# A change to a kernel

A Trainium2 kernel in Tile for eight cores. Each change is traced through the code before it is run; then its result is given, and at the end why.

## The inputs

From the reference program:

~~~python
kernel_name = 'mk_adj_resnorm_d2_adj_512_10e2f9'
_drawn_inputs = setup_float32
def setup_float32(seed: int = 0):
    np.random.seed(seed)
    _w = jnp.asarray
    def _rec_inputs():
        import jax
        import jax.numpy as jnp
        _gk = jax.random.key(0)
        x = -0.0005207 + 1.001 * jax.random.normal(jax.random.fold_in(_gk, 1), (16, 1024, 512), jnp.float32)
        _w = (1.0 + jnp.arange(1024, dtype=jnp.float32)) ** -0.5
        _w = _w / _w.mean()
        _pij = jnp.clip(0.015625 * _w[:, None] * _w[None, :], 0.0, 1.0)
        _a = jax.random.uniform(jax.random.fold_in(_gk, 2), (16, 1024, 1024)) < _pij
        _a = jnp.logical_or(_a, jnp.eye(1024, dtype=bool))
        _af = _a.astype(jnp.float32)
        adj = _af
        return x, adj
    x, adj = _rec_inputs()
    def _L0_gnn_setup():
        import jax, jax.numpy as jnp
        import numpy as np
        N = 4096
        F_IN = 512
        UNITS = 64
        HEADS = 8
        NEG_BIG = -10000000000.0
        key = jax.random.key(0)
        ks = jax.random.split(key, 7)
        X = jax.random.normal(ks[0], (1, N, F_IN), dtype=jnp.float32)
        A = (jax.random.uniform(ks[1], (1, N, N)) < 0.008).astype(jnp.float32)
        A = jnp.maximum(A, jnp.eye(N, dtype=jnp.float32)[None])
        glorot = lambda k, shp: jax.random.uniform(k, shp, jnp.float32, -1.0, 1.0) * jnp.sqrt(6.0 / (shp[-2] + shp[-1]))
        W = glorot(ks[2], (HEADS, F_IN, UNITS))
        b = jnp.zeros((HEADS, UNITS), dtype=jnp.float32)
        a_self = glorot(ks[3], (HEADS, UNITS, 1))[..., 0]
        a_neigh = glorot(ks[4], (HEADS, UNITS, 1))[..., 0]
        return {'X': X, 'A': A, 'W': W, 'b': b, 'a_self': a_self, 'a_neigh': a_neigh}
    _L0_gnn_all = _L0_gnn_setup()
    _L0_gnn_in = {k: v for k, v in _L0_gnn_all.items() if k in ('W', 'b', 'a_self', 'a_neigh', )}
    del _L0_gnn_all
    def _L1_gnn_setup():
        import jax, jax.numpy as jnp
        import numpy as np
        EPS = 1e-06
        key = jax.random.key(0)
        k1, k2, k3 = jax.random.split(key, 3)
        B, N, F, O = (8, 4096, 512, 512)
        x = jax.random.normal(k1, (B, N, F), dtype=jnp.float32)
        adj = jax.random.uniform(k2, (B, N, N), dtype=jnp.float32)
        W = jax.random.normal(k3, (O, 2 * F), dtype=jnp.float32) * (1.0 / np.sqrt(2 * F))
        return {'x': x, 'adj': adj, 'W': W}
    _L1_gnn_all = _L1_gnn_setup()
    _L1_gnn_in = {k: v for k, v in _L1_gnn_all.items() if k in ('W', )}
    del _L1_gnn_all
    return {
        "x": x,
        "adj": adj,
        "L0_gnn_W": _L0_gnn_in["W"],
        "L0_gnn_b": _L0_gnn_in["b"],
        "L0_gnn_a_self": _L0_gnn_in["a_self"],
        "L0_gnn_a_neigh": _L0_gnn_in["a_neigh"],
        "L1_gnn_W": _L1_gnn_in["W"],
    }
def setup_float32(seed=0):
    import zlib
    import numpy as np
    out = dict(_drawn_inputs(seed))
    spreads = {'L0_gnn_b': (0.0, 0.1)}
    factors = {}
    for name, (base, spread) in spreads.items():
        noise = np.random.default_rng([zlib.crc32(name.encode()), seed]).standard_normal(out[name].shape)
        drawn = base * np.exp(spread * noise) if base else spread * noise
        out[name] = jnp.asarray(drawn.astype(out[name].dtype))
    for name, factor in factors.items():
        out[name] = (out[name] * factor).astype(out[name].dtype)
    return out
def setup_inputs():
    return {k: jnp.asarray(v).astype(jnp.bfloat16) for k, v in setup_float32(0).items()}
~~~

## The kernel

This version passes the check below.

~~~python
from concourse import mybir, bass
from concourse.libnrt import PhysicalAddress, get_dma_mask_from_physical, logical_to_physical_core_id
from concourse.masks import make_identity
bf16 = mybir.dt.bfloat16
f32 = mybir.dt.float32
ALU = mybir.AluOpType
AF = mybir.ActivationFunctionType
ENG = mybir.EngineType
N, F, H, U = 1024, 512, 8, 64
NT, KT = N // 128, F // 128
NG = 2
TYPES = {0: "DMDMDMDM", 1: "DMDMDMDM"}
POOL = {"D": (0,), "M": (0, 1)}
ORDER = {"D": (1, 2, 3, 0), "M": (2, 3, 0, 1)}
TBUFS = {"D": 5, "M": 7}
BOUND = 50.0
def heads_of(g, kinds):
    return [h for h in range(H) if TYPES[g][h] in kinds]
def merge(main, side, start=0.0, end=1.0):
    n, m = len(main), len(side)
    k = 0
    for i, c in enumerate(main):
        c()
        due = m if end <= start else int(m * min(1.0, max(0.0, ((i + 1) / n - start) / (end - start))) + 1e-9)
        while k < due:
            side[k]()
            k += 1
    while k < m:
        side[k]()
        k += 1
def input_shard_spec():
    c = ("core_a", "core_b", "hbm")
    return {"x": (c, None, None), "adj": (c, None, None)}
def order_after(tc, later, earlier):
    tc.add_manual_dep(later.ins, earlier.ins.name,
                      mybir.DependencyInfo(mybir.DependencyClass.NoSync, mybir.DependencyReason.DATA),
                      reason="first matmul of the bank clears it")
def kernel(tc, ins, outs):
    nc = tc.nc
    x_d, adj_d, out = ins["x"], ins["adj"], outs[0]
    W0_d, b_d, as_d, an_d, W1_d = (ins["L0_gnn_W"], ins["L0_gnn_b"], ins["L0_gnn_a_self"], ins["L0_gnn_a_neigh"],
                                   ins["L1_gnn_W"])
    V, S, G, T_ = nc.vector, nc.scalar, nc.gpsimd, nc.tensor
    recv = nc.dram_tensor("recv", [7, NG * NT, 128, F], bf16)
    r_dram = nc.dram_tensor("r_rows", [NG, H, N], bf16)
    n_dram = nc.dram_tensor("n_rows", [NG, H, N], f32)
    with (
        tc.sbuf_pool(name="const", bufs=1) as cp,
        tc.sbuf_pool(name="big", bufs=1) as bp,
        tc.sbuf_pool(name="work", bufs=2) as wp,
        tc.sbuf_pool(name="small", bufs=4) as sp,
        tc.psum_pool(name="pg", bufs=4) as pg,
        tc.psum_pool(name="po", bufs=4) as po,
    ):
        ident = cp.tile([128, 128], bf16, name="ident")
        make_identity(nc, ident[:])
        ones = cp.tile([128, 128], bf16, name="ones")
        G.memset(ones[:], 1.0)
        eps_t = cp.tile([128, 1], f32, name="eps")
        G.memset(eps_t[:], 1e-5)
        brow = cp.tile([1, H * U], bf16, name="brow")
        a_s = cp.tile([128, 4], bf16, name="a_s")
        a_n = cp.tile([128, 4], bf16, name="a_n")
        ablk = cp.tile([128, 72], bf16, name="ablk")
        W0 = cp.tile([128, KT, H, U], bf16, name="W0")
        x_t = [bp.tile([128, NT, F], bf16, name="x%d" % g) for g in range(NG)]
        def load_x(g, eng):
            for q in range(2):
                eng.dma_start(out=x_t[g][:, 4 * q:4 * q + 4, :],
                              in_=x_d[g, 512 * q:512 * q + 512, :].rearrange("(t p) f -> p t f", p=128))
        a_nat = {}
        def load_a(g, eng):
            for ib in range(NT):
                a_nat[g, ib] = wp.tile([128, N], bf16, name="anat", bufs=10)
                eng.dma_start(out=a_nat[g, ib][:], in_=adj_d[g, ib * 128:ib * 128 + 128, :])
        for kt in range(KT):
            nc.sync.dma_start(out=W0[:, kt, :, :],
                                in_=W0_d[:, kt * 128:kt * 128 + 128, :].rearrange("h p u -> p h u"))
        nc.gpsimd.dma_start(out=a_s[:], in_=as_d[:, :].rearrange("(a b) u -> (b u) a", b=2))
        nc.gpsimd.dma_start(out=a_n[:], in_=an_d[:, :].rearrange("(a b) u -> (b u) a", b=2))
        nc.gpsimd.dma_start(out=brow[:], in_=b_d[:, :].rearrange("(o h) u -> o (h u)", o=1))
        load_x(0, nc.sync)
        load_x(1, nc.sync)
        load_a(0, nc.sync)
        W1n = [wp.tile([128, 2, 2 * F], bf16, name="TD", bufs=5) for _ in range(2)]
        for q in range(2):
            nc.sync.dma_start(out=W1n[q][:],
                              in_=W1_d[256 * q:256 * q + 256, :].rearrange("(t p) f -> p t f", p=128))
        G.memset(ablk[:], 0.0)
        for b in range(2):
            G.tensor_copy(out=ablk[64 * b:64 * b + 64, b:b + 55:18], in_=a_s[64 * b:64 * b + 64, :])
            G.tensor_copy(out=ablk[64 * b:64 * b + 64, 8 + b:8 + b + 55:18], in_=a_n[64 * b:64 * b + 64, :])
        Wa = cp.tile([128, KT, 16], bf16, name="Wa")
        Wl = cp.tile([128, KT, 16], bf16, name="Wl")
        def make_wa():
            W0T = wp.tile([128, 4, F], bf16, name="TD", bufs=5)
            for hp in range(4):
                ps = pg.tile([128, F], bf16, name="g")
                for kt in range(KT):
                    T_.transpose(ps[:, kt * 128:kt * 128 + 128], W0[:, kt, 2 * hp:2 * hp + 2, :], ident[:])
                (S.copy if hp % 2 else V.tensor_copy)(out=W0T[:, hp, :], in_=ps[:])
            ps = pg.tile([128, KT, 16], f32, name="g")
            first = None
            for kt in range(KT):
                for hp in range(4):
                    mm = T_.matmul(ps[:, kt, :], lhsT=W0T[:, hp, kt * 128:kt * 128 + 128],
                                   rhs=ablk[:, 16 * hp:16 * hp + 16], start=first is None, stop=kt == 3 and hp == 3)
                    if first is not None:
                        order_after(tc, mm, first)
                    first = mm
            V.tensor_copy(out=Wa[:], in_=ps[:])
            V.tensor_tensor(out=Wl[:], in0=ps[:], in1=Wa[:], op=ALU.subtract)
        xT, w_, iw_, vv_, r_, AT, fv, R_ = {}, {}, {}, {}, {}, {}, {}, {}
        top = cp.tile([128, NG], f32, name="top")
        def x_transpose(g):
            xT[g] = bp.tile([128, KT, N], bf16, name="xT", bufs=2)
            for q in range(4):
                ps = pg.tile([128, KT, 256], bf16, name="g")
                for it in range(2):
                    for kt in range(KT):
                        T_.transpose(ps[:, kt, it * 128:it * 128 + 128],
                                     x_t[g][:, 2 * q + it, kt * 128:kt * 128 + 128], ident[:])
                (S.copy if q % 2 else V.tensor_copy)(out=xT[g][:, :, 256 * q:256 * q + 256], in_=ps[:])
        def scalars(g):
            ps = pg.tile([128, NT, 16], f32, name="g")
            prev = None
            for it in range(NT):
                for kt in range(KT):
                    mm = T_.matmul(ps[:, it, :], lhsT=xT[g][:, kt, it * 128:it * 128 + 128], rhs=Wa[:, kt, :],
                                   start=prev is None, stop=it == NT - 1 and kt == KT - 1)
                    if prev is not None:
                        order_after(tc, mm, prev)
                    prev = mm
            V.tensor_reduce(out=top[:, g:g + 1], in_=ps[:], axis=mybir.AxisListType.XY, op=ALU.max,
                            apply_absolute_value=True)
            sc = cp.tile([128, NT, 16], f32, name="sc%d" % g)
            V.tensor_scalar(out=sc[:], in0=ps[:], scalar1=BOUND, scalar2=-BOUND, op0=ALU.min, op1=ALU.max)
            r_[g] = cp.tile([128, NT, H], bf16, name="r%d" % g)
            w_[g] = cp.tile([128, NT, H], f32, name="w%d" % g)
            iw_[g] = cp.tile([128, NT, H], f32, name="iw%d" % g)
            vv_[g] = cp.tile([128, NT, H], f32, name="vv%d" % g)
            S.activation(out=r_[g][:], in_=sc[:, :, 0:8], func=AF.Exp, scale=-0.8)
            S.activation(out=w_[g][:], in_=sc[:, :, 8:16], func=AF.Exp, scale=0.8)
            S.activation(out=iw_[g][:], in_=sc[:, :, 8:16], func=AF.Exp, scale=-0.8)
            S.activation(out=vv_[g][:], in_=sc[:, :, 8:16], func=AF.Exp, scale=0.2)
            for h in range(H):
                pass
            V.tensor_tensor(out=vv_[g][:, :, 1:8:2], in0=vv_[g][:, :, 1:8:2], in1=w_[g][:, :, 1:8:2], op=ALU.mult)
        def r_rows(g):
            rr = wp.tile([H, N], bf16, name="rr", bufs=1)
            ps = pg.tile([H, N], bf16, name="g")
            for it in range(NT):
                T_.transpose(ps[:, it * 128:it * 128 + 128], r_[g][:, it, :], ident[:])
            S.copy(out=rr[:], in_=ps[:])
            nc.sync.dma_start(out=r_dram[g], in_=rr[:])
        def load_r(g):
            for h in range(H):
                if TYPES[g][h] != "P":
                    R_[g, h] = wp.tile([128, N], bf16, name="R", bufs=8)
                    nc.sync.dma_start(out=R_[g, h][:], in_=r_dram[g, h:h + 1, :].broadcast_to([128, N]))
        def exact_attention(g):
            sn = cp.tile([128, NT, 16], f32, name="sn")
            fh = cp.tile([128, NT, U], bf16, name="fh")
            with tc.For_i(0, NT, 1) as it:
                ps = pg.tile([128, 16], f32, name="g")
                for kt in range(KT):
                    for Wp in (Wa, Wl):
                        T_.matmul(ps[:], lhsT=xT[g][:, kt, bass.ds(it * 128, 128)], rhs=Wp[:, kt, :],
                                  start=kt == 0 and Wp is Wa, stop=kt == KT - 1 and Wp is Wl)
                V.tensor_copy(out=sn[:, bass.ds(it, 1), :], in_=ps[:].unsqueeze(1))
            for h in range(H):
                nc.sync.dma_start(out=n_dram[g, h].rearrange("(t p) -> p t", p=128), in_=sn[:, :, 8 + h])
            with tc.For_i(0, H, 1) as h:
                with tc.For_i(0, NT, 1) as jt:
                    ps = pg.tile([128, U], f32, name="g")
                    T_.matmul(ps[:], lhsT=ones[0:1, :], rhs=brow[:, bass.ds(h * U, U)], start=True, stop=False)
                    for kt in range(KT):
                        T_.matmul(ps[:], lhsT=xT[g][:, kt, bass.ds(jt * 128, 128)], rhs=W0[:, kt, bass.ds(h, 1), :],
                                  start=False, stop=kt == KT - 1)
                    V.tensor_copy(out=fh[:, bass.ds(jt, 1), :], in_=ps[:].unsqueeze(1))
                nb = wp.tile([128, N], f32, name="TM", bufs=7)
                nc.sync.dma_start(out=nb[:], in_=n_dram[g, bass.ds(h, 1), :].broadcast_to([128, N]))
                with tc.For_i(0, NT, 1) as it:
                    am = wp.tile([128, N], bf16, name="TM", bufs=7)
                    nc.sync.dma_start(out=am[:], in_=adj_d[g, bass.ds(it * 128, 128), :])
                    e = wp.tile([128, N], f32, name="TM", bufs=7)
                    mk = wp.tile([128, N], f32, name="TM", bufs=7)
                    p = wp.tile([128, N], bf16, name="diag")
                    pT = wp.tile([128, NT, 128], bf16, name="diag")
                    one = sp.tile([128, 4], f32, name="one")
                    V.tensor_copy(out=one[:, 0:1].unsqueeze(2), in_=sn[:, bass.ds(it, 1), bass.ds(h, 1)])
                    S.activation(out=e[:], in_=nb[:], func=AF.Identity, bias=one[:, 0:1])
                    V.scalar_tensor_tensor(out=e[:], in0=e[:], scalar=0.2, in1=e[:], op0=ALU.mult, op1=ALU.max)
                    V.tensor_scalar(out=mk[:], in0=am[:], scalar1=1e10, scalar2=-1e10, op0=ALU.mult, op1=ALU.add)
                    V.tensor_tensor(out=e[:], in0=e[:], in1=mk[:], op=ALU.add)
                    V.tensor_reduce(out=one[:, 1:2], in_=e[:], axis=mybir.AxisListType.X, op=ALU.max, negate=True)
                    S.activation(out=p[:], in_=e[:], func=AF.Exp, bias=one[:, 1:2], accum_out=one[:, 2:3])
                    V.reciprocal(out=one[:, 3:4], in_=one[:, 2:3])
                    ps = pg.tile([128, NT, 128], bf16, name="g")
                    for jt in range(NT):
                        T_.transpose(ps[:, jt, :], p[:, jt * 128:jt * 128 + 128], ident[:])
                    V.tensor_copy(out=pT[:], in_=ps[:])
                    ps = pg.tile([128, U], f32, name="g")
                    for jt in range(NT):
                        T_.matmul(ps[:], lhsT=pT[:, jt, :], rhs=fh[:, jt, :], start=jt == 0, stop=jt == NT - 1)
                    hb = sp.tile([128, 1, U], bf16, name="hx", bufs=1)
                    V.tensor_scalar(out=hb[:, 0, :], in0=ps[:], scalar1=one[:, 3:4], scalar2=0.0, op0=ALU.mult,
                                    op1=ALU.max)
                    xs = x_t[g][:, bass.ds(it, 1), bass.ds(h * U, U)]
                    V.tensor_tensor(out=xs, in0=xs, in1=hb[:], op=ALU.add)
        cnt = cp.tile([1, 1], mybir.dt.int32, name="cnt")
        def count_bad():
            bad = cp.tile([128, NG], bf16, name="bad")
            V.tensor_scalar(out=bad[:], in0=top[:], scalar1=BOUND, scalar2=None, op0=ALU.is_gt)
            ps = pg.tile([1, NG], f32, name="g")
            T_.matmul(ps[:], lhsT=ones[:, 0:1], rhs=bad[:], start=True, stop=True)
            tot = cp.tile([1, 1], f32, name="tot")
            V.tensor_reduce(out=tot[:], in_=ps[:], axis=mybir.AxisListType.X, op=ALU.add)
            V.tensor_copy(out=cnt[:], in_=tot[:])
        def guard():
            val = nc.values_load(cnt[0:1, 0:1], min_val=0, max_val=128 * NG)
            with tc.If(val > 0):
                for g in range(NG):
                    exact_attention(g)
                for g in range(NG):
                    V.memset(xT[g][:], 0.0)
                V.memset(brow[:], 0.0)
                V.memset(fv[0][:, :, :, 0:U], 0.0)
        def at_chunks(g):
            AT[g] = bp.tile([128, NT, N], bf16, name="AT%d" % g)
            def tr(ib):
                ps = pg.tile([128, NT, 128], bf16, name="g")
                for jt in range(NT):
                    T_.transpose(ps[:, jt, :], a_nat[g, ib][:, jt * 128:jt * 128 + 128], ident[:])
                (V.tensor_copy if g == 0 and ib % 2 else S.copy)(out=AT[g][:, :, ib * 128:ib * 128 + 128], in_=ps[:])
            return [lambda ib=ib: tr(ib) for ib in range(NT)]
        def feat_chunks(g):
            fv[g] = bp.tile([128, NT, H, U + 1], bf16, name="fv", bufs=2)
            def one(jt):
                V.tensor_copy(out=fv[g][:, jt, :, U:U + 1], in_=vv_[g][:, jt, :].unsqueeze(2))
                ps = pg.tile([128, H, U], f32, name="g")
                T_.matmul(ps[:], lhsT=ones[0:1, :], rhs=brow[:], start=True, stop=False)
                for kt in range(KT):
                    T_.matmul(ps[:], lhsT=xT[g][:, kt, jt * 128:jt * 128 + 128], rhs=W0[:, kt, :, :], start=False,
                              stop=kt == KT - 1)
                V.tensor_tensor(out=fv[g][:, jt, :, 0:U], in0=ps[:],
                                in1=vv_[g][:, jt, :].unsqueeze(2).broadcast_to([128, H, U]), op=ALU.mult)
            return [lambda jt=jt: one(jt) for jt in range(NT)]
        rdeg, deg, uT = {}, {}, {}
        def head_chunks(g, h):
            kind = TYPES[g][h]
            st = {}
            def acc(it, lhsT, rhs, stop):
                b = it // 4
                mm = T_.matmul(st["O"][b][:, it % 4, 0:rhs.shape[-1]], lhsT=lhsT, rhs=rhs, start=b not in st,
                               stop=stop and it % 4 == 3)
                if b in st:
                    order_after(tc, mm, st[b])
                st[b] = mm
            st["T"] = {}
            def make(q):
                Tt = st["T"][q] = wp.tile([128, 2, N], bf16, name="T" + kind, bufs=TBUFS[kind])
                for e in range(2):
                    jt = 2 * q + e
                    if kind == "M":
                        S.activation(out=Tt[:, e, :], in_=R_[g, h][:], func=AF.Relu, bias=-1.0,
                                     scale=iw_[g][:, jt, h:h + 1])
                    else:
                        V.tensor_scalar(out=Tt[:, e, :], in0=R_[g, h][:], scalar1=w_[g][:, jt, h:h + 1],
                                        scalar2=None, op0=ALU.max)
                eng = G if q in POOL[kind] else V
                eng.tensor_tensor(out=Tt[:], in0=Tt[:], in1=AT[g][:, 2 * q:2 * q + 2, :], op=ALU.mult)
            def use(n):
                q = ORDER[kind][n]
                if n == 0:
                    st["O"] = [po.tile([128, 4, U + 1], f32, name="O") for _ in range(2)]
                Tt = st["T"].pop(q)
                for e in range(2):
                    jt = 2 * q + e
                    for it in range(NT):
                        sl = slice(it * 128, it * 128 + 128)
                        if kind != "D":
                            acc(it, AT[g][:, jt, sl], fv[g][:, jt, h, :], False)
                        acc(it, Tt[:, e, sl], fv[g][:, jt, h, :], n == 3 and e == 1)
                if n == 3:
                    O = st["O"]
                    rec = sp.tile([128, NT], f32, name="rec")
                    hb = sp.tile([128, NT, U], bf16, name="hb", bufs=2)
                    for b in range(2):
                        bs = slice(4 * b, 4 * b + 4)
                        V.reciprocal(out=rec[:, bs].unsqueeze(2), in_=O[b][:, :, 64:65])
                        V.scalar_tensor_tensor(out=hb[:, bs, :], in0=O[b][:, :, 0:64], scalar=0.0,
                                               in1=rec[:, bs].unsqueeze(2).broadcast_to([128, 4, U]),
                                               op0=ALU.max, op1=ALU.mult)
                        xs = x_t[g][:, bs, h * U:h * U + U]
                        V.tensor_tensor(out=xs, in0=xs, in1=hb[:, bs, :], op=ALU.add)
            return [lambda q=q: make(q) for q in range(4)], [lambda n=n: use(n) for n in range(4)]
        def degrees(g):
            deg[g] = cp.tile([128, NT], f32, name="deg%d" % g)
            rdeg[g] = cp.tile([128, NT], f32, name="rdeg%d" % g)
            ps = pg.tile([128, NT], f32, name="g")
            prev = None
            for it in range(NT):
                for jt in range(NT):
                    mm = T_.matmul(ps[:, it:it + 1], lhsT=AT[g][:, jt, it * 128:it * 128 + 128], rhs=ones[:, 0:1],
                                   start=prev is None, stop=it == NT - 1 and jt == NT - 1)
                    if prev is not None:
                        order_after(tc, mm, prev)
                    prev = mm
            V.tensor_scalar(out=deg[g][:], in0=ps[:], scalar1=1e-6, scalar2=None, op0=ALU.max)
            V.reciprocal(out=rdeg[g][:], in_=deg[g][:])
        def u_transpose(g, kt):
            if kt == 0:
                uT[g] = bp.tile([128, KT, N], bf16, name="xT", bufs=2)
            ps = pg.tile([128, N], bf16, name="g")
            for it in range(NT):
                T_.transpose(ps[:, it * 128:it * 128 + 128], x_t[g][:, it, kt * 128:kt * 128 + 128], ident[:])
            S.copy(out=uT[g][:, kt, :], in_=ps[:])
        def att_chunks():
            heads = [[head_chunks(g, h) for h in (2 * k, 2 * k + 1)] for g in range(NG) for k in range(KT)]
            chunks = [[], []]
            chunks[0] = list(heads[0][1][0])
            chunks[0].insert(2, heads[0][0][0][0])
            late = None
            for n, (D, M) in enumerate(heads):
                g = n // KT
                for q in range(4):
                    if q < 3:
                        chunks[g].append(D[0][q + 1])
                    elif n + 1 < len(heads):
                        chunks[g].append(heads[n + 1][0][0][0])
                    if n + 1 < len(heads):
                        chunks[g].append(heads[n + 1][1][0][q])
                    chunks[g].append(D[1][q])
                    chunks[g].append(M[1][q])
                    if q == 1 and late:
                        chunks[g].append(late)
                        late = None
                late = lambda g=g, kt=n % KT: u_transpose(g, kt)
                if n % KT == KT - 1:
                    chunks[g].append(late)
                    late = None
            return chunks
        W1T = cp.tile([128, 8, F], bf16, name="W1T")
        def centre_w1():
            sums = cp.tile([128, 8], f32, name="w1s")
            junk = sp.tile([128, F], bf16, name="tt", bufs=3)
            for q in range(2):
                for t in range(2):
                    for hf in range(2):
                        c = 4 * q + 2 * t + hf
                        S.activation(out=junk[:], in_=W1n[q][:, t, hf * F:hf * F + F], func=AF.Copy,
                                     accum_out=sums[:, c:c + 1])
            V.tensor_scalar(out=sums[:], in0=sums[:], scalar1=1.0 / F, scalar2=None, op0=ALU.mult)
            for q in range(2):
                for t in range(2):
                    for hf in range(2):
                        c = 4 * q + 2 * t + hf
                        wsl = W1n[q][:, t, hf * F:hf * F + F]
                        V.tensor_scalar(out=wsl, in0=wsl, scalar1=sums[:, c:c + 1], scalar2=None, op0=ALU.subtract)
        def w1_transpose(q):
            for kt in (2 * q, 2 * q + 1):
                ps = pg.tile([128, F], bf16, name="g")
                for ob in range(4):
                    T_.transpose(ps[:, ob * 128:ob * 128 + 128], W1n[ob // 2][:, ob % 2, kt * 128:kt * 128 + 128], ident[:])
                S.copy(out=W1T[:, kt, :], in_=ps[:])
        def layer1_chunks(g, ot):
            st = {"t1": {}}
            def stats(b):
                if b == 0:
                    st["mv"] = sp.tile([128, NT, 2], f32, name="mv0", bufs=1)
                    for n in ("rs", "sd", "dr", "q", "e1"):
                        st[n] = sp.tile([128, NT], f32, name=n + "0", bufs=1)
                mv = st["mv"]
                bs = slice(4 * b, 4 * b + 4)
                for it in range(4 * b, 4 * b + 4):
                    bt = sp.tile([128, 6], f32, name="st")
                    V.bn_stats(out=bt[:], in_=x_t[g][:, it, :])
                    V.bn_aggr(out=mv[:, it, :], in_=bt[:])
                sd, rs, dr, q, e1 = (st[n][:, bs] for n in ("sd", "rs", "dr", "q", "e1"))
                S.activation(out=sd.unsqueeze(2), in_=mv[:, bs, 1:2], func=AF.Sqrt, bias=eps_t[:])
                V.reciprocal(out=rs, in_=sd)
                V.tensor_tensor(out=dr, in0=deg[g][:, bs], in1=rs, op=ALU.mult)
                V.tensor_tensor(out=q, in0=rdeg[g][:, bs], in1=sd, op=ALU.mult)
                V.tensor_scalar(out=e1.unsqueeze(2), in0=mv[:, bs, 1:2], scalar1=1e-5, scalar2=1e-5, op0=ALU.add,
                                op1=ALU.mult)
                if b == 1:
                    st["y"] = bp.tile([128, NT, F], bf16, name="fv", bufs=2)
            def proj(t, off):
                ps = pg.tile([128, F], f32, name="g")
                for kt in range(KT):
                    T_.matmul(ps[:], lhsT=uT[g][:, kt, t * 128:t * 128 + 128], rhs=W1T[:, off + kt, :],
                              start=kt == 0, stop=kt == KT - 1)
                return ps
            def ymm(jt):
                S.activation(out=st["y"][:, jt, :], in_=proj(jt, KT)[:], func=AF.Copy, scale=st["rs"][:, jt:jt + 1])
            def z1mm(it):
                st["t1"][it] = sp.tile([128, F], bf16, name="t1", bufs=4)
                S.activation(out=st["t1"][it][:], in_=proj(it, 0)[:], func=AF.Copy, scale=st["dr"][:, it:it + 1])
            def zmm(it):
                sl = slice(it * 128, it * 128 + 128)
                ps = pg.tile([128, F], f32, name="g")
                T_.matmul(ps[:], lhsT=ident[:], rhs=st["t1"][it][:], start=True, stop=False)
                for jt in range(NT):
                    T_.matmul(ps[:], lhsT=AT[g][:, jt, sl], rhs=st["y"][:, jt, :], start=False, stop=jt == NT - 1)
                tt = sp.tile([128, F], bf16, name="tt", bufs=3)
                S.activation(out=tt[:], in_=ps[:], func=AF.Relu, scale=st["q"][:, it:it + 1])
                V.tensor_tensor(out=tt[:], in0=tt[:], in1=x_t[g][:, it, :], op=ALU.add)
                bt = sp.tile([128, 6], f32, name="st")
                mv = sp.tile([128, 2], f32, name="mv1")
                V.bn_stats(out=bt[:], in_=tt[:])
                V.bn_aggr(out=mv[:], in_=bt[:])
                rs = sp.tile([128, 1], f32, name="rs1")
                S.activation(out=rs[:], in_=mv[:, 1:2], func=AF.Sqrt, bias=st["e1"][:, it:it + 1])
                V.reciprocal(out=rs[:], in_=rs[:])
                V.tensor_scalar(out=ot[it][:, :], in0=tt[:], scalar1=mv[:, 0:1], scalar2=rs[:], op0=ALU.subtract,
                                op1=ALU.mult)
            z1 = [lambda t=t: z1mm(t) for t in range(NT)]
            z2 = [lambda t=t: zmm(t) for t in range(NT)]
            mixed = z1[:4] + [c for t in range(4) for c in (z2[t], z1[t + 4])] + z2[4:]
            return [lambda: stats(0), lambda: stats(1)] + [lambda t=t: ymm(t) for t in range(NT)] + mixed
        ot = {0: [wp.tile([128, F], bf16, name="ot%d" % i, bufs=1) for i in range(NT)]}
        at0 = at_chunks(0)
        with tc.manual_schedule(engines={ENG.PE, ENG.Activation, ENG.DVE}):
            warm = wp.tile([128, F], bf16, name="rr", bufs=1)
            V.memset(warm[:], 0.0)
            ps = pg.tile([128, F], f32, name="g")
            for _ in range(11):
                T_.matmul(ps[:], lhsT=warm[:, 0:128], rhs=warm[:], start=True, stop=True)
            make_wa()
            x_transpose(0)
            scalars(0)
            f0 = feat_chunks(0)
            f0[0]()
            r_rows(0)
            f0[1]()
            x_transpose(1)
            scalars(1)
            f0[2]()
            r_rows(1)
            count_bad()
            for c in f0[3:4] + at0[:4]:
                c()
        tc.no_sync_barrier()
        guard()
        load_r(0)
        for c in f0[4:5] + at0[4:6] + f0[5:6] + at0[6:] + f0[6:] + [centre_w1]:
            c()
        load_a(1, nc.sync)
        load_r(1)
        att = att_chunks()
        merge(att[0], feat_chunks(1) + [lambda: degrees(0)] + [lambda q=q: w1_transpose(q) for q in range(4)]
              + at_chunks(1) + [lambda: degrees(1)], 0.0, 0.7)
        merge(att[1], layer1_chunks(0, ot[0]), 0.0, 0.75)
        ot1 = [wp.tile([128, 4, F], bf16, name="TD", bufs=5) for _ in range(2)]
        ot[1] = [ot1[i // 4][:, i % 4, :] for i in range(NT)]
        for c in layer1_chunks(1, ot[1]):
            c()
        send(tc, nc, out, recv, ot)
def send(tc, nc, out, recv, ot):
    npc = NG * NT
    tiles = [ot[g][t] for g in range(NG) for t in range(NT)]
    with tc.collective(replica_groups=[list(range(8))], shared_outs=[recv[:, :, :, :]], sems=npc // 2) as cc:
        for arm in tc.SwitchCoreId([ENG.Pool, ENG.SP], n=256):
            r = arm.logical % 8
            base = arm.logical - r
            me = int(arm) % 128
            dst = logical_to_physical_core_id(base, arm.node_id_4, trn_type="TRN2")
            if r:
                pa = PhysicalAddress.from_phys(dst, node_id=arm.node_id_4)
                mask = get_dma_mask_from_physical(me, dst)
                for i in range(npc):
                    cc.remote_dma(recv[r - 1, i], tiles[i][:, :], remote_sem=cc.sems[i // 2], pid=pa.pnc,
                                  routing_id=pa.rid, dma_engine_mask=mask)
            else:
                cc.wait_entry_barrier(synchronizes=[recv[:, :, :, :]])
                n = 0
                for k in range(1, 8):
                    src = logical_to_physical_core_id(base + k, arm.node_id_4, trn_type="TRN2")
                    n += bin(get_dma_mask_from_physical(src, dst)).count("1")
                for i in range(0, npc, 2):
                    for t in (i, i + 1):
                        nc.sync.dma_start(out=out[t // 8, (t % 8) * 128:(t % 8) * 128 + 128, :], in_=tiles[t][:, :])
                    cc.wait_inc(cc.sems[i // 2], 2 * n, acquire=[recv[:, i:i + 2]])
                    for t in (i, i + 1):
                        nc.sync.dma_start(out=out[2 + t // 8:16:2, (t % 8) * 128:(t % 8) * 128 + 128, :],
                                          in_=recv[:, t])
~~~

## The check

Each version is built for the chip and then run in the instruction-level simulator with its race detector on. The run must end, and the outputs must be finite and agree with the reference within bounds. A version can fail by a data race, a semaphore race, a deadlock, NaN or inf, wrong values, a read of memory that it has not written, or a refusal by the build. The simulator fills memory that was never written with NaN and refuses most reads of bytes that still belong to an earlier tile. Tile gives a tile its slot at its first write; tiles of one tag take their slots in the order in which the code first writes them, while other ready work may be reordered; a deadlock over slots is found when the kernel is built.

## Change 1, to the kernel above

~~~diff
--- before.py
+++ after.py
@@ -80,8 +80,8 @@
         nc.gpsimd.dma_start(out=a_n[:], in_=an_d[:, :].rearrange("(a b) u -> (b u) a", b=2))
         nc.gpsimd.dma_start(out=brow[:], in_=b_d[:, :].rearrange("(o h) u -> o (h u)", o=1))
         load_x(0, nc.sync)
+        load_a(0, nc.sync)
         load_x(1, nc.sync)
-        load_a(0, nc.sync)
         W1n = [wp.tile([128, 2, 2 * F], bf16, name="TD", bufs=5) for _ in range(2)]
         for q in range(2):
             nc.sync.dma_start(out=W1n[q][:],
@@ -183,18 +183,18 @@
                 with tc.For_i(0, NT, 1) as it:
                     am = wp.tile([128, N], bf16, name="TM", bufs=7)
                     nc.sync.dma_start(out=am[:], in_=adj_d[g, bass.ds(it * 128, 128), :])
-                    e = wp.tile([128, N], f32, name="TM", bufs=7)
-                    mk = wp.tile([128, N], f32, name="TM", bufs=7)
+                    both = bp.tile([128, 2, N], f32, name="fv", bufs=2)
+                    e, mk = both[:, 0, :], both[:, 1, :]
                     p = wp.tile([128, N], bf16, name="diag")
                     pT = wp.tile([128, NT, 128], bf16, name="diag")
                     one = sp.tile([128, 4], f32, name="one")
                     V.tensor_copy(out=one[:, 0:1].unsqueeze(2), in_=sn[:, bass.ds(it, 1), bass.ds(h, 1)])
-                    S.activation(out=e[:], in_=nb[:], func=AF.Identity, bias=one[:, 0:1])
-                    V.scalar_tensor_tensor(out=e[:], in0=e[:], scalar=0.2, in1=e[:], op0=ALU.mult, op1=ALU.max)
-                    V.tensor_scalar(out=mk[:], in0=am[:], scalar1=1e10, scalar2=-1e10, op0=ALU.mult, op1=ALU.add)
-                    V.tensor_tensor(out=e[:], in0=e[:], in1=mk[:], op=ALU.add)
-                    V.tensor_reduce(out=one[:, 1:2], in_=e[:], axis=mybir.AxisListType.X, op=ALU.max, negate=True)
-                    S.activation(out=p[:], in_=e[:], func=AF.Exp, bias=one[:, 1:2], accum_out=one[:, 2:3])
+                    S.activation(out=e, in_=nb[:], func=AF.Identity, bias=one[:, 0:1])
+                    V.scalar_tensor_tensor(out=e, in0=e, scalar=0.2, in1=e, op0=ALU.mult, op1=ALU.max)
+                    V.tensor_scalar(out=mk, in0=am[:], scalar1=1e10, scalar2=-1e10, op0=ALU.mult, op1=ALU.add)
+                    V.tensor_tensor(out=e, in0=e, in1=mk, op=ALU.add)
+                    V.tensor_reduce(out=one[:, 1:2], in_=e, axis=mybir.AxisListType.X, op=ALU.max, negate=True)
+                    S.activation(out=p[:], in_=e, func=AF.Exp, bias=one[:, 1:2], accum_out=one[:, 2:3])
                     V.reciprocal(out=one[:, 3:4], in_=one[:, 2:3])
                     ps = pg.tile([128, NT, 128], bf16, name="g")
                     for jt in range(NT):
@@ -319,15 +319,14 @@
         def att_chunks():
             heads = [[head_chunks(g, h) for h in (2 * k, 2 * k + 1)] for g in range(NG) for k in range(KT)]
             chunks = [[], []]
-            chunks[0] = list(heads[0][1][0])
-            chunks[0].insert(2, heads[0][0][0][0])
+            first = [c for q in range(4) for c in (heads[0][1][0][q], heads[0][0][0][q])]
             late = None
             for n, (D, M) in enumerate(heads):
                 g = n // KT
                 for q in range(4):
-                    if q < 3:
+                    if q < 3 and n:
                         chunks[g].append(D[0][q + 1])
-                    elif n + 1 < len(heads):
+                    elif q == 3 and n + 1 < len(heads):
                         chunks[g].append(heads[n + 1][0][0][0])
                     if n + 1 < len(heads):
                         chunks[g].append(heads[n + 1][1][0][q])
@@ -340,7 +339,7 @@
                 if n % KT == KT - 1:
                     chunks[g].append(late)
                     late = None
-            return chunks
+            return first, chunks
         W1T = cp.tile([128, 8, F], bf16, name="W1T")
         def centre_w1():
             sums = cp.tile([128, 8], f32, name="w1s")
@@ -431,24 +430,33 @@
             x_transpose(0)
             scalars(0)
             f0 = feat_chunks(0)
+            r_rows(0)
+            load_r(0)
             f0[0]()
-            r_rows(0)
+            for c in at0:
+                c()
+            first, att = att_chunks()
+            first[0]()
             f0[1]()
+            first[1]()
+            f0[2]()
+            first[2]()
             x_transpose(1)
+            first[3]()
+            f0[3]()
             scalars(1)
-            f0[2]()
+            first[4]()
             r_rows(1)
+            first[5]()
+            f0[4]()
             count_bad()
-            for c in f0[3:4] + at0[:4]:
+            for c in (first[6], f0[5], first[7], f0[6], f0[7]):
                 c()
         tc.no_sync_barrier()
         guard()
-        load_r(0)
-        for c in f0[4:5] + at0[4:6] + f0[5:6] + at0[6:] + f0[6:] + [centre_w1]:
-            c()
+        centre_w1()
         load_a(1, nc.sync)
         load_r(1)
-        att = att_chunks()
         merge(att[0], feat_chunks(1) + [lambda: degrees(0)] + [lambda q=q: w1_transpose(q) for q in range(4)]
               + at_chunks(1) + [lambda: degrees(1)], 0.0, 0.7)
         merge(att[1], layer1_chunks(0, ot[0]), 0.0, 0.75)
~~~

### Trace

1. The hunks in order.
 - Loads: `load_a(0, nc.sync)` moves before `load_x(1, nc.sync)`. Tags `anat` (10 slots) and `x1`; the `TD` loads of `W1n` still follow.
 - `exact_attention`: `e` and `mk` leave tag `TM` (7) and become two halves of `both`, [128, 2, 1024] f32, in tag `fv` (2, pool `bp`).
 - `att_chunks`: head pair 0 now has all eight makes in `first`; the loop skips `D[0][q + 1]` at n = 0; the return is a pair.
 - Schedule: `load_r(0)`, all of `at0`, all of `f0` and all of `first` go into the manual block, before `no_sync_barrier` and `guard()`. After the guard come `centre_w1()`, `load_a(1)`, `load_r(1)` and the merges. Tags `R`, `TM`, `TD`, `fv`, `AT0`, `g`.

2. Loads. `anat` has 10 slots and `load_a(0)` takes 8, so no load waits for a release. `x_transpose(1)` reads `x_t[1]`, whose tile is written by the later `load_x(1)`, and Tile tracks that dependence. The move only changes arrival times.

3. `both` in `fv`. Size per partition: 2 × 1024 × 4 = 8192 bytes. `fv[g]` is 8 × 8 × 65 × 2 = 8320 bytes, so the slot does not grow. Is a slot free at the guard? `fv[0]` holds one and stays live into att[0]; the other is empty, because `feat_chunks(1)` is called after the guard. The two `both` tiles (g = 0, g = 1) are used one after the other, so the second slot serves each in turn from the free pool. Operands: `e` and `mk` are [128, 1024] f32 slices in SBUF, partition start 0, and `e` is written by the Identity activation before the max reads it; `mk` is written from `am` before the add. These are legal.

4. `TM` around the guard. `first` leaves four `TM` tiles of head 0 live (M makes q = 0..3) when the guard is reached. Of 7 slots, 3 remain; `nb` and `am` need 2. In the previous form four tiles (`nb`, `am`, `e`, `mk`) would not have fitted beside four live ones, which is what the move to `fv` serves. In att[0] at n = 0, q = 0 the make for the next M head is the fifth live tile, then `M[1][0]` frees one. That fits.

5. Guard values. All eight `f0` chunks now precede the guard, where earlier some ran after it on a zeroed `xT` and `brow`. Could stale features survive a taken branch? `V.memset(fv[0][:, :, :, 0:U], 0.0)` clears every feature column for all jt and all heads, leaving only the denominators. The makes already done (from `R_`, `AT`, `w_` and `iw_`) do not carry features. That closes it.

6. Reads moved earlier. `first[0]` is M make q = 0: it reads `R_[0, 0]`, written by `load_r(0)` from `r_dram`, after `r_rows(0)`; `iw_[0]` from `scalars(0)`; `AT[0][:, 0:2, :]`, filled by the loop over `at0` just above. `AT[0]` exists since `at0 = at_chunks(0)` runs before the block. `att_chunks()` is called when `fv`, `vv_` and `TYPES` exist, and the lambdas read `fv[1]` and `AT[1]` only when run. Each moved read has its writer above it. `R` has 8 slots and 8 heads, and `load_r(1)` recycles them in att order, as heads of g = 0 finish.

7. `TD`, 5 slots: who holds them, in first-write order?
 - `W1n[0]` and `W1n[1]`, written by the two DMAs after the adjacency loads: 2 slots. Their last readers are the transposes in `w1_transpose`, each reading `W1n[ob // 2]` for both tiles, which sit in the side list of `merge(att[0], ...)`. `centre_w1()` also comes after the guard.
 - `W0T` in `make_wa`: 1 slot, released once the matmuls into `Wa`'s bank have read it. After that 3 slots are free.
 - Head 0 is kind "D" (`"DMDMDMDM"`). Its makes: `first` is M0, D0, M1, D1, M2, D2, M3, D3, so `first[1]`, `first[3]`, `first[5]`, `first[7]` each allocate `wp.tile([128, 2, N], bf16, name="T" + kind, bufs=TBUFS[kind])` with tag `TD`, 5 slots.
 
 Count: after `first[1]` live 2 + 1 = 3; after `first[3]` 4; after `first[5]` 5. `first[7]` asks for a sixth.

8. Can a slot come free before `first[7]`? D tiles are released by `use`: `Tt = st["T"].pop(q)` and its matmuls. The first D use is `D[1][0]` (q = 1 by `ORDER`), which is only in `chunks[0]` and runs in `merge(att[0], ...)`, after `tc.no_sync_barrier()` and `guard()`. The `W1n` tiles are released still later, by `w1_transpose(q)` in the same merge. So no release of a `TD` tile lies between `first[5]` and `first[7]`.

9. Could the scheduler pull a use ahead? `first[7]` begins with `V.tensor_scalar(out=Tt[:, e, :], ...)` on the Vector engine inside `tc.manual_schedule(engines={ENG.PE, ENG.Activation, ENG.DVE})`. The use's matmuls are PE work beyond `tc.no_sync_barrier()`, so they cannot be mixed with instructions before it. The guard itself waits on `count_bad`, which is written before `first[7]`, but leaving the block still needs `first[7]` placed. The wait is therefore: D3's first write needs a `TD` slot; the slot needs a use after the guard; the use needs the program to pass D3.

10. The count set against the earlier code. There only `heads[0][0][0][0]` (D0) came first, then `D[0][q + 1]` followed by `D[1][q]`. Live D tiles: D0, D1 → use 1 frees D1; D0, D2 → use frees D2; D0, D3 → use frees D3; then the next head's D0 and this D0. Never above 2, plus `W1n` 2, gives 4 of 5. So the bound of 5 was met there and the new total of 6 is a real excess, not a miscounted constant.

11. Remaining places. `rr` has one slot used by `warm`, `rr` g = 0, `rr` g = 1 in turn, each released by its reader. In the loop at n = 0 the `q < 3 and n` test leaves out just the makes that `first` holds, so no tile is made twice. PSUM tag `g` keeps four slots with short lives.

12. Weighing. Values, guard branch, sizes and `TM` hold. The `TD` excess is independent of timing and data: six simultaneously live tiles, five slots, with every release beyond the guard. The forecast is a deadlock over slots, found at the build when D3's first write can never be placed.

Verdict before the run: it deadlocks (chance of passing: 4 in 100).

### Result

The version deadlocked.

~~~text
concourse.bass_interp.DeadlockException: Deadlock detected!
Tile TD_614 (needed by I-615, InstTensorScalarPtr from kernel.py::269) is waiting for a slot of tag 'TD' (without tag= or offset=, a tile's tag is its name) of pool 'work' (bufs=5); all of that tag's slots are held by TD_155, TD_156, TD_453, TD_510, TD_583.
If the tiles on a line above must be live at the same time, raise bufs= for their tag or give some of them another tag.
Core 0, ins I-616, InstTensorScalarPtr from kernel.py::269 deadlocked waiting for instruction I-615, InstTensorScalarPtr from kernel.py::269 to start in instruction I-616
Core 0, ins I-617, InstTensorTensor from kernel.py::272 deadlocked waiting for instruction I-615, InstTensorScalarPtr from kernel.py::269 to complete in instruction I-617
Core 0, ins I-617, InstTensorTensor from kernel.py::272 deadlocked waiting for instruction I-616, InstTensorScalarPtr from kernel.py::269 to complete in instruction I-617
Core 0, ins I-618, InstTensorCopy from kernel.py::240 deadlocked waiting for instruction I-617, InstTensorTensor from kernel.py::272 to start in instruction I-618
Core 0, ins I-625, InstTensorTensor from kernel.py::246 deadlocked waiting for instruction I-618, InstTensorCopy from kernel.py::240 to start in instruction I-625
Core 0, ins I-626, InstTensorCopy from kernel.py::240 deadlocked waiting for instruction I-625, InstTensorTensor from kernel.py::246 to start in instruction I-626
Core 0, ins I-633, InstTensorTensor from kernel.py::246 deadlocked waiting for instruction I-626, InstTensorCopy from kernel.py::240 to start in instruction I-633
Core 0, ins I-635, InstTileBarrier from kernel.py::455 deadlocked waiting for instruction I-625, InstTensorTensor from kernel.py::246 to start in instruction I-635
Core 0, ins I-635, InstTileBarrier from kernel.py::455 deadlocked waiting for instruction I-626, InstTensorCopy from kernel.py::240 to start in instruction I-635
Core 0, ins I-635, InstTileBarrier from kernel.py::455 dead
~~~

## Trying a fix

Steps 7 and 8 found it: `TD_614` is D3, written by `first[7]`; likely `TD_155` and `TD_156` are `W1n`, the other three D0, D1, D2. D3 can follow `D[1][0]`; a sixth 4096-byte slot would crowd SBUF.

~~~diff
--- before.py
+++ after.py
@@ -325,5 +325,5 @@
                 g = n // KT
                 for q in range(4):
-                    if q < 3 and n:
+                    if q < 3 and (n or q == 2):
                         chunks[g].append(D[0][q + 1])
                     elif q == 3 and n + 1 < len(heads):
@@ -451,5 +451,5 @@
             f0[4]()
             count_bad()
-            for c in (first[6], f0[5], first[7], f0[6], f0[7]):
+            for c in (first[6], f0[5], f0[6], f0[7]):
                 c()
         tc.no_sync_barrier()
~~~

Two `W1n` and D0 to D2 fill the five `TD` slots at the guard. D3 is now made after `D[1][0]` and `D[1][1]`, just before `D[1][2]` reads it, and exactly once. `TM` peaks at 6 of 7 in the guard. `chunks[0]` has 66 entries; its 22 side chunks end after entry 47, before head pair 4 needs `AT[1]` after entry 48. A hidden fault in the guard's `both` is the main risk. Chance of passing: 88 in 100.

The patched version deadlocked.

~~~text
concourse.bass_interp.DeadlockException: Deadlock detected!
Tile TM_710 (needed by I-646, BassTileConditionalBlock from kernel.py::222) is waiting for a slot of tag 'TM' (without tag= or offset=, a tile's tag is its name) of pool 'work' (bufs=7); only 4 of that tag's slots are held (by TM_441, TM_465, TM_567, TM_602), but this control-flow block can't start until as many are free as its body uses.
Tile TD_1054 (needed by I-1055, InstTensorScalarPtr from kernel.py::269) is waiting for a slot of tag 'TD' (without tag= or offset=, a tile's tag is its name) of pool 'work' (bufs=5); all of that tag's slots are held by TD_155, TD_156, TD_453, TD_510, TD_583.
[cut]
~~~

### A second try, on top of the first

The first fault is gone: D3, now `TD_1054`, waits behind the guard because `D[1][0]` does. A second fault that it hid shows, which step 4 missed. Block `I-646` needs `TM_710`; four `TM` slots are held, likely by M0 to M3 from `first`, leaving three of seven. `exact_attention` runs for two values of `g`, and each call makes `nb` and `am`: four tiles, though two live at a time. A block reserves its slots before it starts, likely by tile count up to `bufs`. By that count `both` asks for two `fv` slots where `fv[0]` leaves one; the message is cut, so this is unconfirmed. Making `nb`, `am` and `both` once in the If and passing them to both calls needs two `TM` slots and one `fv` slot, and keeps all early M makes.

~~~diff
--- before.py
+++ after.py
@@ -159,5 +159,5 @@
                     R_[g, h] = wp.tile([128, N], bf16, name="R", bufs=8)
                     nc.sync.dma_start(out=R_[g, h][:], in_=r_dram[g, h:h + 1, :].broadcast_to([128, N]))
-        def exact_attention(g):
+        def exact_attention(g, nb, am, both):
             sn = cp.tile([128, NT, 16], f32, name="sn")
             fh = cp.tile([128, NT, U], bf16, name="fh")
@@ -179,10 +179,7 @@
                                   start=False, stop=kt == KT - 1)
                     V.tensor_copy(out=fh[:, bass.ds(jt, 1), :], in_=ps[:].unsqueeze(1))
-                nb = wp.tile([128, N], f32, name="TM", bufs=7)
                 nc.sync.dma_start(out=nb[:], in_=n_dram[g, bass.ds(h, 1), :].broadcast_to([128, N]))
                 with tc.For_i(0, NT, 1) as it:
-                    am = wp.tile([128, N], bf16, name="TM", bufs=7)
                     nc.sync.dma_start(out=am[:], in_=adj_d[g, bass.ds(it * 128, 128), :])
-                    both = bp.tile([128, 2, N], f32, name="fv", bufs=2)
                     e, mk = both[:, 0, :], both[:, 1, :]
                     p = wp.tile([128, N], bf16, name="diag")
@@ -221,6 +218,9 @@
             val = nc.values_load(cnt[0:1, 0:1], min_val=0, max_val=128 * NG)
             with tc.If(val > 0):
+                nb = wp.tile([128, N], f32, name="TM", bufs=7)
+                am = wp.tile([128, N], bf16, name="TM", bufs=7)
+                both = bp.tile([128, 2, N], f32, name="fv", bufs=2)
                 for g in range(NG):
-                    exact_attention(g)
+                    exact_attention(g, nb, am, both)
                 for g in range(NG):
                     V.memset(xT[g][:], 0.0)
~~~

The block now asks for two `TM` slots with three free and one `fv` slot with one free, whether tiles or peak use are counted. Tiles made outside a loop and first written inside it already occur with `sn` and `fh`, and rewrites wait for earlier readers. Slot sizes do not grow. After the guard, `D[1][0]` frees a `TD` slot for D3. The remaining risk is a further wait that the cut message leaves out. Chance of passing: 84 in 100.

The patched version passed the check.

The run confirms the two patches together; whether the `both` hunk was needed is not shown, since it rests on a guess about `fv`. They cure both slot faults in the build; the patched version was not run on a chip. Given up: D3 is no longer made before the guard, and the two guard calls share their tiles. "`TM` peaks at 6 of 7" counted live tiles, not the block's demand. Fewer early M makes could also mend `TM`.

## Why change 1 failed

The rule that decides the first fault is in the message: a first write waits for a slot of its tag, and every holder's release may lie behind that write. Before the change, each `D[0][q + 1]` was followed by a `D[1][q]`, so D tiles never exceeded two and `TD` stood at 4 of 5.

The second fault has its own rule, also from a message: for a tag like `TM`, whose slots none of the block's own tiles hold yet, a control-flow block cannot start until as many slots are free as its body uses, up to `bufs`. With three `TM` slots free the guard did not start, so two live tiles at a time is not the measure of what its body uses. The earlier code met this rule by reaching `guard()` before any M make existed, with all seven `TM` slots free.

On a chip. The build stops while the instructions are being ordered, so no program exists and nothing reaches a chip.

The trace in hindsight. The first fault was found. Steps 7 and 8 decided it: 2 + 1, 2 + 2, 2 + 3 live tiles, then a sixth with no release before the merge. Step 10's count of 4 of 5 for the earlier code recounts correctly.

Step 4 is false where it lets the guard pass because "`nb` and `am` need 2", and step 12 repeats it with "`TM` hold". The first try's forecast made the same count, and its run refuted it. The build stopped earlier in the first run, so this second fault was hidden. Step 3's view is that one free `fv` slot serves both `both` tiles in turn; the patched version makes that tile once.

Two side statements are also false. Step 4 says "four `TM` tiles of head 0", but `heads[0][1]` is head 1, kind M; the count of four stands. Step 6 says `first[0]` "reads `R_[0, 0]`"; it reads `R_[0, 1]`, which `load_r(0)` also writes. Neither touches the first finding.

To carry over. When tile-producing chunks are hoisted ahead of a barrier or guard that their consumers stay behind, add up all tiles of the tag live at that point, including long-lived ones loaded earlier under the same tag, and compare the sum with `bufs`. For a control-flow block, check also, for a tag whose slots none of the block's own tiles hold yet, that the slots left free cover what its whole body uses, up to `bufs`, which can exceed its peak of live tiles.
